# A change to a kernel

A Trainium2 kernel in Tile. Each change is traced through the code before it is run; then its result is given, and at the end why.

## The inputs

From the reference program:

~~~python
kernel_name = 'mk_adj_resnorm_d4_adj_512_0ef04c'
~~~

The reference program's inputs, by name, type and shape:

~~~text
x: float32 [128, 64, 512]
adj: float32 [128, 64, 64]
nodemask: bool [128, 64]
L0_gnn_W1: float32 [1024, 512]
L0_gnn_b1: float32 [1024]
L0_gnn_gamma: float32 [1024]
L0_gnn_beta: float32 [1024]
L0_gnn_W2: float32 [512, 1024]
L0_gnn_b2: float32 [512]
L1_gnn_w: float32 [512, 512]
L1_gnn_a: float32 [512]
L2_gnn_W1: float32 [512, 512]
L2_gnn_b1: float32 [512]
L2_gnn_W2: float32 [512, 512]
L2_gnn_b2: float32 [512]
L2_gnn_W3: float32 [512, 512]
L2_gnn_b3: float32 [512]
L3_gnn_W_qkv: float32 [512, 1536]
L3_gnn_W_out: float32 [512, 512]
L3_gnn_b_out: float32 [512]
~~~

## The kernel

This version passes the check below. Parts that the changes do not touch are left out, as marked.

~~~python
from contextlib import ExitStack, nullcontext
import concourse.bass as bass
import concourse.tile as tile
from concourse import mybir
from concourse.masks import make_identity
from concourse._compat import with_exitstack
FP = mybir.dt.float32
U8 = mybir.dt.uint8
AF = mybir.ActivationFunctionType
ALU = mybir.AluOpType
AX = mybir.AxisListType
P = 128
C = 64
D = 512
DH = 1024
HEADS = 8
G = 4
T = G * P
KD = D // P
Q = 256
EPS = 1e-5
BIG = 3.4028234663852886e38
TINY = 1.1754943508222875e-38
LA = LD = LG = 0.33
B11, B21, B22, T1, T2, T3, T4 = range(7)
ORDER = (B11, T1, T2, B21, T3, B22, T4)
RING = 20
# ... lines 28 to 56 left out
):
    nc = tc.nc
    NT = x.shape[0]
    NPAIR = NT // P
    NGRP = NPAIR // G
    SCALE = 64 ** -0.5
    const = ctx.enter_context(tc.tile_pool(name="const", bufs=1))
    wring = ctx.enter_context(tc.tile_pool(name="wring", bufs=RING))
    xp = ctx.enter_context(tc.tile_pool(name="xp", bufs=3))
    big = ctx.enter_context(tc.tile_pool(name="big", bufs=8))
    sp = ctx.enter_context(tc.tile_pool(name="sp", bufs=3))
    work = ctx.enter_context(tc.tile_pool(name="work", bufs=7))
    grp = ctx.enter_context(tc.tile_pool(name="grp", bufs=2))
    small = ctx.enter_context(tc.tile_pool(name="small", bufs=4))
    dram = ctx.enter_context(tc.tile_pool(name="dram", bufs=1, space=bass.MemoryType.DRAM))
    ps_acc = ctx.enter_context(tc.tile_pool(name="ps_acc", bufs=4, space=bass.MemoryType.PSUM))
    ps_gt = ctx.enter_context(tc.tile_pool(name="ps_gt", bufs=4, space=bass.MemoryType.PSUM))
    ident = const.tile([P, P], FP, name="ident")
    make_identity(nc, ident)
    ones = const.tile([P, P], FP, name="ones")
    nc.vector.memset(ones, 1.0)
    eps_t = const.tile([P, 1], FP, name="eps_t")
    nc.vector.memset(eps_t, EPS)
    identc = const.tile([P, C], FP, name="identc")
    nc.vector.tensor_add(identc, ident[:, 0:C], ident[:, C:P])
    def in_turn(*engines):
        stack = ExitStack()
        for e in engines:
            before = next((i for i in reversed(nc.cur_bb.bb.instructions) if i.engine == e), None)
            if before is not None:
                stack.enter_context(tc.issue_after(before))
        return stack
    PE, DVE, ACT, POOL, SP = (
# ... lines 90 to 93 left out
        def __init__(self, engine, kind):
            self.engine, self.kind = engine, kind
        def __getattr__(self, name):
            op = getattr(self.engine, name)
            if self.kind not in strict:
                return op
            def call(*args, **kwargs):
                with in_turn(self.kind):
                    return op(*args, **kwargs)
            return call
    ten, vec, act = Engine(nc.tensor, PE), Engine(nc.vector, DVE), Engine(nc.scalar, ACT)
    def load_group(q):
        g0 = q * 2 * G
        xg = xp.tile([P, G, D], FP, name=f"x_{q}", tag="x")
        xsrc = x[q * T : (q + 1) * T, :].rearrange("(p t) d -> t p d", t=P)
        atc = grp.tile([P, G, C], FP, name=f"atc_{q}", tag="atc", bufs=3)
# ... lines 110 to 114 left out
        else:
            load_adn(g)
            wb = grp.tile([P, G, C], FP, name=f"wb_{q}", tag="wb", bufs=1)
# ... lines 118 to 127 left out
    def load_adn(g):
        g0 = g["q"] * 2 * G
        g["adn"] = grp.tile([P, G, C], FP, name=f"adn_{g['q']}", tag="adn", bufs=2)
        nc.sync.dma_start(out=g["adn"], in_=adj[g0 : g0 + 2 * G].rearrange("(p g) i e -> (g i) p e", g=2))
    def load_atx(g):
        g0 = g["q"] * 2 * G
        atx = grp.tile([P, 2, C], FP, name=f"atx_{g['q']}", tag="atx", bufs=3)
        for h in range(2):
            nc.sync.dma_start(
                out=atx[h * C : (h + 1) * C],
                in_=adjT[g0 : g0 + 2 * G].rearrange("(a z) e i -> z e a i", z=4)[1 + h],
            )
        g["atx"] = atx
    def load_masks(g):
        q = g["q"]
        mj = grp.tile([P, 2, 2, C], U8, name=f"mj_{q}", tag="mj", bufs=3)
# ... lines 144 to 148 left out
        mr = grp.tile([P, G, C], U8, name=f"mr_{q}", tag="mr", bufs=3)
# ... lines 150 to 156 left out
    def load_row(src, n, name):
        t = const.tile([P, n], FP, name=name)
        nc.gpsimd.dma_start(out=t, in_=src.partition_broadcast(P))
        return t
    def load_col(src, n, name):
        t = const.tile([P, n], FP, name=name)
        nc.gpsimd.dma_start(out=t, in_=src.rearrange("(c p) -> p c", p=P))
        return t
    b1_bc = const.tile([P, DH], FP, name="b1_bc")
    ga_col = load_col(gamma, DH // P, "ga_col")
    be_col = load_col(beta, DH // P, "be_col")
    wa_bc = const.tile([P, D], FP, name="wa_bc")
    bw_bc = const.tile([P, D], FP, name="bw_bc")
    mcol = const.tile([P, NPAIR], FP, name="mcol")
    mi = const.tile([P, NPAIR], FP, name="mi")
    mcol8 = const.tile([P, NPAIR], U8, name="mcol8")
    mi8 = const.tile([P, NPAIR], U8, name="mi8")
    def load_masks_cols():
        nc.gpsimd.dma_start(out=mcol8, in_=mask_col)
        nc.gpsimd.dma_start(out=mi8, in_=mask_i)
    class Weight:
        def __init__(self, src, col0, name, halves=1, scaled=False):
            self.src, self.col0, self.name, self.halves, self.scaled = src, col0, name, halves, scaled
            self.kept = []
        def quad_src(self, u, k, n):
            r0, c0 = (u * 2 + k) * 2 * P, self.col0 + n * Q
            return self.src[r0 : r0 + 2 * P, c0 : c0 + Q].rearrange("(c p) n -> p c n", p=P)
        def tile(self, what, q, u):
            return wring.tile([P, 2, Q], FP, name=f"{self.name}{what}_{q}_{u}", tag="wq")
        def load(self, q, what, u):
            t = self.tile(f"w{what}", q, u)
            if what < 3 and not self.scaled:
                k, n = ((0, 0), (1, 0), (1, 1))[what]
                nc.sync.dma_start(out=t, in_=self.quad_src(u, k, n))
            else:
                nc.sync.dma_start(out=t, in_=self.kept[u][what])
            return t
        def load_quads(self, q=0):
            quads = []
            for u in range(self.halves):
                b = {}
                for k, n in ((0, 0), (1, 0), (0, 1), (1, 1)):
                    b[k, n] = self.tile(f"b{k}{n}", q, u)
                    nc.sync.dma_start(out=b[k, n], in_=self.quad_src(u, k, n))
                quads.append(b)
            return quads
        def make(self, quads):
            for got in self.making(quads):
                pass
            return got
        def making(self, quads):
            got = [[None] * self.halves for _ in range(7)]
            to_keep = []
            for u, b in enumerate(quads):
                t1, t2, t3, t4 = (self.tile(f"t{n}", 0, u) for n in range(1, 5))
# ... lines 212 to 220 left out
                for what, t in (whole | made if self.scaled else made).items():
                    kept[what] = dram.tile([P, 2, Q], FP, name=f"{self.name}k{what}_{u}", tag=f"{self.name}k{what}_{u}")
# ... lines 223 to 230 left out
        def load_raw(self):
            self.raw = []
            for u in range(self.halves):
                t = big.tile([P, 4, 2, Q], FP, name=f"{self.name}r_{u}", tag="big")
                for n, (k, m) in enumerate(((0, 0), (0, 1), (1, 1), (1, 0))):
                    nc.sync.dma_start(out=t[:, n], in_=self.quad_src(u, k, m))
                self.raw.append(t)
        def scale(self):
            self.quads = []
            for u, raw in enumerate(self.raw):
                s = big.tile([P, 4, 2, Q], FP, name=f"{self.name}s_{u}", tag="big")
# ... lines 242 to 251 left out
        def beta_times(self):
            bb = sp.tile([P, DH // P, P], FP, name="bb", tag="s")
            nc.gpsimd.tensor_copy(bb, be_col.unsqueeze(2).to_broadcast([P, DH // P, P]))
            ps = ps_acc.tile([P, 2, Q], FP, name="bwps", tag="acc")
# ... lines 256 to 268 left out
    w_g = [Weight(t, 0, f"gw{'abc'[n]}") for n, t in enumerate((gW1, gW2, gW3))]
# ... lines 270 to 273 left out
    class Stream:
        def __init__(self, uses):
# ... lines 276 to 286 left out
            self.uses = uses
        def pump(self, uses=None):
            end = len(self.todo) - uses if uses else 0
            while len(self.todo) > end and self.held + self.todo[0][3] <= RING:
# ... lines 291 to 300 left out
        def make(self, wt, q):
            if q == 0 and wt in self.to_make:
                with in_turn(DVE):
                    self.here[wt, 0] = wt.make(self.to_make.pop(wt))
        def make_half(self, wt):
            with in_turn(DVE):
                if wt in self.to_make:
                    self.half = wt.making(self.to_make.pop(wt))
                    next(self.half)
                else:
                    self.here[wt, 0] = next(self.half)
        def keep(self, wt):
            wt.make(by_pairs[wt])
            self.held -= 4 * wt.halves
            self.pump()
        def used(self, wt):
            self.held -= 4 if not wt.scaled else 0
            self.pump()
        def take(self, wt, q, what):
            self.pump()
            at = self.uses.index((wt, q))
            if what == ORDER[3] and at + 1 < len(self.uses):
                self.make(*self.uses[at + 1])
            if q == 0:
                self.make(wt, q)
            if q > 0:
                return self.here.pop((wt, q, what))
            return self.here[wt, q][what]
        def done(self, wt, q, what):
            if q > 0:
                self.held -= wt.halves
            else:
                self.held -= 2 if what == ORDER[0] else 1
            self.pump()
    def load_wa():
        a_bc = work.tile([P, D], FP, name="a_bc", tag="w")
        nc.gpsimd.dma_start(out=a_bc, in_=a.partition_broadcast(P))
        wr = []
        for c in range(KD):
            t = work.tile([P, D], FP, name=f"wr_{c}", tag="w")
            nc.sync.dma_start(out=t, in_=w[c * P : (c + 1) * P, :])
            wr.append(t)
        return a_bc, wr
    def make_wa(a_bc, wr):
        wa_col = small.tile([P, KD], FP, name="wa_col", tag="wa_col", bufs=1)
        for c in range(KD):
            vec.scalar_tensor_tensor(
                wr[c], wr[c], 1.0, a_bc, ALU.mult, ALU.mult, accum_out=wa_col[:, c : c + 1]
            )
        dg = work.tile([P, KD, P], FP, name="wa_diag", tag="w")
        for c in range(KD):
            vec.tensor_scalar_mul(dg[:, c, :], ident, wa_col[:, c : c + 1])
        return dg
    def spread_wa(dg):
        ps = ps_gt.tile([P, D], FP, name="wa_ps", tag="gt")
        ten.matmul(ps, ones, dg.rearrange("p c d -> p (c d)"), start=True, stop=True)
        act.copy(wa_bc, ps)
    def bcast(t, n):
        return t.unsqueeze(2).to_broadcast([P, n, C])
    def row2(t, c0):
        return t[:, c0 : c0 + Q].unsqueeze(1).to_broadcast([P, 2, Q])
    def rstd(mv, n, key, at=slice(None)):
        rs = small.tile([P, n], FP, name=f"rs_{key}", tag="rs")
        act.activation(rs[:, at], mv[:, at, 1], AF.Sqrt, bias=eps_t)
        vec.reciprocal(rs[:, at], rs[:, at])
        return rs
    def layer_norm(xg, key, pairs=range(G), late=()):
        mv = small.tile([P, G, 2], FP, name=f"mv_{key}", tag="mv")
        for p in pairs:
            st = small.tile([P, 6], FP, name=f"st_{key}_{p}", tag="st")
            vec.bn_stats(st, xg[:, p, :])
            vec.bn_aggr(mv[:, p, :], st)
        rs = rstd(mv, G, key, slice(pairs[0], pairs[-1] + 1))
        def scale(ps):
            for p in ps:
                vec.tensor_scalar(
                    xg[:, p, :], xg[:, p, :], mv[:, p, 0:1], rs[:, p : p + 1], ALU.subtract, ALU.mult
                )
        scale(p for p in pairs if p not in late)
        return lambda: scale(late)
    def graph_T(src, mat, dst, duo, key, both=False):
        ps = [ps_gt.tile([P, 4, 2, C], FP, name=f"gt_{key}_{duo}_{g}", tag="gt") for g in range(2)]
# ... lines 383 to 399 left out
    last_add = {}
    def newest(engine):
        return next(i for i in reversed(nc.cur_bb.bb.instructions) if i.engine == engine)
    def behind(key):
        return tc.issue_after(last_add[key]) if key in last_add else nullcontext()
    class Left:
        def __init__(self, key):
            self.key = key
            self.t = big.tile([P, KD, T], FP, name=f"aT_{key}", tag="big")
        def quad(self, m, k):
            return self.t[:, 2 * k : 2 * k + 2, m * Q : (m + 1) * Q]
        def sums(self):
            s = sp.tile([P, 3, 2, Q], FP, name=f"s_{self.key}", tag="s")
            s1, s2, s4 = (s[:, n] for n in range(3))
            s3 = self.quad(1, 0)
            vec.tensor_add(s1, s3, self.quad(1, 1))
            vec.tensor_sub(s2, s1, self.quad(0, 0))
            vec.tensor_sub(s3, self.quad(0, 0), s3)
            vec.tensor_sub(s4, self.quad(0, 1), s2)
            self.left = {
                B11: self.quad(0, 0), B21: self.quad(0, 1), B22: s4, T4: self.quad(1, 1),
                T1: s1, T2: s2, T3: s3,
            }
            return self
    def product(acc, lefts, wt_q, what, first, last, flipped):
        ws = stream.take(*wt_q, what)
        n_k = 2 * len(lefts)
# ... lines 427 to 439 left out
    def multiply(lefts, wt_q, dst, key, flipped=False, res=None, stops=(3,), then=None, held={}):
        acc = [ps_acc.tile([P, 2, Q], FP, name=f"{n}_{key}", tag="acc") for n in "ab"]
        def snap(ps, m, n, what):
            t = work.tile([P, 2, Q], FP, name=f"{what}_{key}", tag="w")
            last_add[f"{key}.{what}"] = (act.copy(t, ps) if res is None else vec.tensor_add(t, ps, res(m, n))).ins
            return t
        pa, pc = acc
        product(pa, lefts, wt_q, B11, True, False, flipped)
        s1 = snap(pa, 0, 0, "u1")
        if 1 in stops:
            yield
        product(pc, lefts, wt_q, T1, True, False, flipped)
        s5 = snap(pc, 1, 1, "u5")
        if 2 in stops:
            yield
        product(pa, lefts, wt_q, T2, False, False, flipped)
        s2 = snap(pa, 0, 1, "u2")
        last_add[f"{key}.p3"] = newest(PE)
        if 3 in stops:
            yield
        pb = ps_acc.tile([P, 2, Q], FP, name=f"c_{key}", tag="acc")
        product(pb, lefts, wt_q, B21, True, True, flipped)
        with behind(held.get(4)):
            vec.tensor_add(dst(0, 0), pb, s1)
        if then:
            then(0, 0, dst(0, 0))
        if 4 in stops:
            yield
        product(pa, lefts, wt_q, T3, False, False, flipped)
        last_add[f"{key}.d"] = vec.tensor_add(dst(1, 1), pa, s5).ins
        if then:
            then(1, 1, dst(1, 1))
        last_add[f"{key}.p5"] = newest(PE)
        if 5 in stops:
            yield
        product(pc, lefts, wt_q, B22, False, True, flipped)
        last_add[f"{key}.p6"] = newest(PE)
        with behind(held.get(6)):
            last_add[key] = vec.tensor_add(dst(0, 1), pc, s2).ins
        if then:
            then(0, 1, dst(0, 1))
        if 6 in stops:
            yield
        product(pa, lefts, wt_q, T4, False, True, flipped)
        last_add[f"{key}.p7"] = newest(PE)
        if then:
            then(1, 0, pa)
        elif res is None:
            act.copy(dst(1, 0), pa)
        else:
            vec.tensor_add(dst(1, 0), pa, res(1, 0))
    def whole(gen):
        for _ in gen:
            pass
    def nat(t):
        return lambda m, n: t[:, 2 * m : 2 * m + 2, n * Q : (n + 1) * Q]
    def turned(t):
        return lambda m, n: t[:, 2 * n : 2 * n + 2, m * Q : (m + 1) * Q]
    def along(dst, src):
        n, B = src.shape[1], 32
        vec.transpose(dst, bcast(src, n))
        for g in range(2):
            for b in range(2):
                here, there = (slice(g * C + k * B, g * C + (k + 1) * B) for k in (b, 1 - b))
                done = vec.transpose(
                    dst[there, :, b * B : (b + 1) * B], src[here].unsqueeze(2).to_broadcast([B, n, B])
                )
        return done
    def prepare(g):
        q, atc = g["q"], g["atc"]
        ht = grp.tile([P, G, C], FP, name=f"ht_{q}", tag="ht", bufs=1)
        vec.tensor_scalar(ht, atc, 0.0, None, ALU.not_equal)
        db = small.tile([P, 2, G], FP, name=f"db_{q}", tag="db")
        vec.reduce_sum(db[:, 1], ht, axis=AX.X)
        hn = grp.tile([P, 2, G, C], FP, name=f"hn_{q}", tag="hn", bufs=1)
        deg = small.tile([P, G], FP, name=f"deg_{q}", tag="deg")
        rowsum = small.tile([P, G], FP, name=f"rowsum_{q}", tag="rowsum")
        def by_rows():
            vec.tensor_scalar(hn[:, 0], g["adn"], 0.0, None, ALU.not_equal)
            vec.reduce_sum(deg, hn[:, 0], axis=AX.X)
            vec.reduce_sum(rowsum, g["adn"], axis=AX.X)
        inv = small.tile([P, 2, G], FP, name=f"inv_{q}", tag="inv")
        def inverse(dst, src):
            vec.tensor_scalar_max(dst, src, TINY)
            vec.reciprocal(dst, dst)
            vec.scalar_tensor_tensor(dst, src, 0.0, dst, ALU.is_gt, ALU.mult)
# ... lines 526 to 535 left out
        cs = small.tile([P, G], FP, name=f"cs_{q}", tag="cs")
        g["cs"], g["rowsum"] = cs, rowsum
        if q > 0:
            if q > 2:
                yield
            rb = grp.tile([P, G, C], FP, name=f"rb_{q}", tag="rb", bufs=1)
            with behind(f"wo_{q - 3}.d"):
                along(rb, inv[:, 0])
        hb = grp.tile([P, G, C], FP, name=f"hb_{q}", tag="hb", bufs=1)
        vec.tensor_mul(hb, ht, bcast(inv[:, 1], G))
        yield
        sm = grp.tile([P, G, C], FP, name=f"smat_{q}", tag="smat", bufs=2)
        s_ps = [ps_gt.tile([P, G, C], FP, name=f"sps_{q}_{h}", tag="gt") for h in range(2)]
# ... lines 549 to 559 left out
        if q == 0:
            yield
            d_ps = [ps_gt.tile([P, G], FP, name=f"dps_{q}_{h}", tag="gt") for h in range(2)]
# ... lines 563 to 577 left out
    def prepare_masks(g):
        q = g["q"]
        mj, mr = g["mj"], g["mr"]
        neg = grp.tile([P, 2, 2, C], FP, name=f"neg_{q}", tag="neg", bufs=1)
# ... lines 582 to 586 left out
        m2 = grp.tile([P, G, C], FP, name=f"m2_{q}", tag="m2", bufs=1)
# ... lines 588 to 593 left out
        g["neg"] = neg
    def shifted(g, key):
        with behind(key):
            for p in range(G):
                vec.tensor_add(g["x"][:, p, :], g["x"][:, p, :], gb3_bc)
            prepare_masks(g)
    def first_half(g):
        q, xg = g["q"], g["x"]
        pair = lambda p: xg[:, p, :]
        left = Left(f"l0_{q}")
        for duo in range(2):
# ... lines 605 to 607 left out
        h = [big.tile([P, 2, DH], FP, name=f"h_{q}_{m}", tag="big") for m in range(2)]
        for n in range(2):
# ... lines 610 to 618 left out
            if n == 0:
                st = small.tile([P, G, 2, 6], FP, name=f"sth_{q}", tag="sth", bufs=2)
# ... lines 621 to 634 left out
        for m in range(2):
            mv = small.tile([P, 2, 2], FP, name=f"mvh_{q}_{m}", tag="mvh")
# ... lines 637 to 645 left out
        for duo in range(2):
# ... lines 647 to 658 left out
        for left in lefts:
# ... lines 660 to 666 left out
        s4 = small.tile([P, G], FP, name=f"s4_{q}", tag="s4")
        for p in range(G):
            prod = work.tile([P, D], FP, name=f"xwa_{q}_{p}", tag="w")
# ... lines 670 to 672 left out
        e = grp.tile([P, G, C], FP, name=f"e_{q}", tag="e", bufs=1)
        along(e, s4)
        t = grp.tile([P, G, C], FP, name=f"t_{q}", tag="t", bufs=1)
# ... lines 676 to 681 left out
        tn = grp.tile([P, G, C], FP, name=f"tn_{q}", tag="tn", bufs=1)
# ... lines 683 to 685 left out
        den = small.tile([P, G], FP, name=f"den_{q}", tag="den")
        vec.reduce_sum(den, tn, axis=AX.X)
        vec.reciprocal(den, den)
        rd = grp.tile([P, G, C], FP, name=f"rd_{q}", tag="rd", bufs=1)
# ... lines 690 to 692 left out
        left = Left(f"l1_{q}")
        for duo in range(2):
# ... lines 695 to 699 left out
        last_add[f"l1s_{q}"] = next(
            i for i in reversed(nc.cur_bb.bb.instructions) if i.engine == DVE
        )
        y = big.tile([P, G, D], FP, name=f"y_{q}", tag="big")
        for _ in multiply([left], (w_l1, q), nat(y), f"l1w_{q}", stops=(5,)):
            yield "p1"
        for p in range(G):
            vec.scalar_tensor_tensor(
                xg[:, p, :], y[:, p, :], g["rowsum"][:, p : p + 1], xg[:, p, :], ALU.mult, ALU.add
            )
        rest = layer_norm(xg, f"l1_{q}", late=(2, 3))
# ... lines 711 to 714 left out
    def row_ratio(g, tn, at):
        n = tn.shape[1]
        ratio = small.tile([P, n], FP, name=f"ratio_{g['q']}_{at.start}", tag="ratio")
        vec.reduce_sum(ratio, tn, axis=AX.X)
        vec.reciprocal(ratio, ratio)
        vec.tensor_mul(ratio, ratio, g["rowsum"][:, at])
        return ratio
    def doubled(g):
        for p in range(G):
            vec.scalar_tensor_tensor(
                g["x"][:, p, :], g["x"][:, p, :], 2.0, b2_bc, ALU.mult, ALU.add
            )
    def constant(g):
        for p in range(G):
            vec.scalar_tensor_tensor(
                g["x"][:, p, :], bw_bc, g["cs"][:, p : p + 1], g["x"][:, p, :], ALU.mult, ALU.add
            )
    def rows_of(p, ts, quads, u0=0, u1=None, ps=None, ns=range(2)):
        if ps is None:
            ps = ps_acc.tile([P, 2, Q], FP, name=f"pp_{p}", tag="acc")
        us = range(len(ts))[u0:u1]
        for n in ns:
            for u in us:
                for c in range(KD):
                    ten.matmul(
                        ps[:, n, :], ts[u][:, c, p * P : (p + 1) * P], quads[u][c // 2, n][:, c % 2],
                        start=(n == 0 and u == 0 and c == 0), stop=(u == len(ts) - 1 and c == KD - 1),
                        skip_group_check=True,
                    )
        return ps
    def first_group(g):
        q, xg = g["q"], g["x"]
        pair = lambda p: xg[:, p, :]
        def stats(mv, st, at, src):
            vec.bn_stats(st, src)
            vec.bn_aggr(mv[:, at, :], st)
        def normed(dst, mv, rs, at):
            vec.tensor_scalar(dst, dst, mv[:, at, 0:1], rs[:, at : at + 1], ALU.subtract, ALU.mult)
        def root(mv, key):
            rs = small.tile([P, 2], FP, name=f"rs_{key}", tag="rs")
            act.activation(rs, mv[:, :, 1], AF.Sqrt, bias=eps_t)
            return rs
        left = Left("l0_0")
        for duo in range(2):
# ... lines 759 to 761 left out
        h = [big.tile([P, 2, DH], FP, name=f"h_0_{m}", tag="big") for m in range(2)]
        sth = small.tile([P, G, 2, 6], FP, name="sth_0", tag="sth", bufs=2)
        def hidden(p, n):
            ps = ps0 if p == n == 0 else rows_of(p, [left.t], by_pairs[w_1[n]])
            hp = h[p // 2][:, p % 2, n * D : (n + 1) * D]
            vec.scalar_tensor_tensor(
                hp, ps.rearrange("p n f -> p (n f)"), g["inv"][:, 0, p : p + 1], b1_bc[:, n * D : (n + 1) * D],
                ALU.mult, ALU.add,
            )
            act.activation(hp, hp, AF.Relu)
        def h_stats(p, n):
            vec.bn_stats(sth[:, p, n, :], h[p // 2][:, p % 2, n * D : (n + 1) * D])
        for p in range(G):
            hidden(p, 0)
# ... lines 776 to 780 left out
        for m in range(2):
            mv = small.tile([P, 2, 2], FP, name=f"mvh_0_{m}", tag="mvh")
# ... lines 783 to 798 left out
        for duo in range(2):
# ... lines 800 to 805 left out
        s4 = small.tile([P, G], FP, name="s4_0", tag="s4")
        e = grp.tile([P, G, C], FP, name="e_0", tag="e", bufs=1)
        t = grp.tile([P, G, C], FP, name="t_0", tag="t", bufs=1)
        tn = grp.tile([P, G, C], FP, name="tn_0", tag="tn", bufs=1)
        ratios = {}
        mvs = [small.tile([P, 2, 2], FP, name=f"mv_l0_0_{d}", tag="mvp") for d in range(2)]
        def out_of_2(p, ps):
            vec.scalar_tensor_tensor(
                pair(p), ps.rearrange("p n f -> p (n f)"), g["inv"][:, 0, p : p + 1], pair(p), ALU.mult, ALU.add
            )
            st = small.tile([P, 6], FP, name=f"st_l0_0_{p}", tag="st")
            stats(mvs[p // 2], st, p % 2, pair(p))
        def scored(d):
            rs = root(mvs[d], f"l0_0_{d}")
            vec.reciprocal(rs, rs)
            for p in range(2 * d, 2 * d + 2):
                normed(pair(p), mvs[d], rs, p % 2)
            for p in range(2 * d, 2 * d + 2):
                prod = work.tile([P, D], FP, name=f"xwa_0_{p}", tag="w")
                vec.scalar_tensor_tensor(
                    prod, pair(p), 1.0, wa_bc, ALU.mult, ALU.mult, accum_out=s4[:, p : p + 1]
                )
            at = slice(2 * d, 2 * d + 2)
            along(e[:, at], s4[:, at])
        def attention(d):
            at = slice(2 * d, 2 * d + 2)
            vec.tensor_add(t[:, at], e[:, at], bcast(s4[:, at], 2))
            act.activation(t[:, at], t[:, at], AF.Tanh, scale=0.125)
            vec.scalar_tensor_tensor(t[:, at], t[:, at], 0.1, t[:, at], ALU.mult, ALU.max)
            act.activation(t[:, at], t[:, at], AF.Exp, scale=8.0)
            vec.tensor_mul(tn[:, at], t[:, at], g["adn"][:, at])
            vec.tensor_mul(t[:, at], t[:, at], g["atc"][:, at])
            ratios[d] = row_ratio(g, tn[:, at], at)
# ... lines 839 to 845 left out
        ps = rows_of(2, hts, w2)
# ... lines 847 to 850 left out
        ps = rows_of(3, hts, w2, 0, 1)
# ... lines 852 to 855 left out
        left = Left("l1_0")
# ... lines 857 to 860 left out
        mvs = [small.tile([P, 2, 2], FP, name=f"mv_l1_0_{d}", tag="mvp") for d in range(2)]
        def out_of_l1(p):
            ps = rows_of(p, [left.t], by_pairs[w_l1])
            vec.scalar_tensor_tensor(
                pair(p), ps.rearrange("p n f -> p (n f)"), ratios[p // 2][:, p % 2 : p % 2 + 1], pair(p), ALU.mult, ALU.add
            )
            st = small.tile([P, 6], FP, name=f"st_l1_0_{p}", tag="st")
            stats(mvs[p // 2], st, p % 2, pair(p))
        def normed_l1(d):
            rs = root(mvs[d], f"l1_0_{d}")
            vec.reciprocal(rs, rs)
            for p in range(2):
                normed(pair(2 * d + p), mvs[d], rs, p)
# ... lines 874 to 888 left out
    def second_half(g):
        q, xg = g["q"], g["x"]
        pair = lambda p: xg[:, p, :]
        left = Left(f"l2_{q}")
        for duo in range(2):
            graph_T(pair, g["atc"], left.t, duo, f"l2_{q}")
        alone = q == 0 or q == NGRP - 1
        if alone:
            left.sums()
        yield "gt"
        if not alone:
            with behind(f"l0w10_{q + 1}.u2"):
                left.sums()
        h1 = Left(f"h1_{q}")
        def relu(m, n, src):
            for c in range(2):
                act.activation(
                    turned(h1.t)(m, n)[:, c], src[:, c], AF.Relu, bias=gb1_col[:, 2 * n + c : 2 * n + c + 1]
                )
        for _ in multiply([left], (w_g[0], q), turned(h1.t), f"l2a_{q}", flipped=True, then=relu if q == 0 else None):
            yield "l2a1"
        if q > 0:
            for c in range(KD):
                act.activation(h1.t[:, c, :], h1.t[:, c, :], AF.Relu, bias=gb1_col[:, c : c + 1])
        h1.sums()
        yield "l2a"
        g2 = big.tile([P, G, D], FP, name=f"g2_{q}", tag="big")
        for _ in multiply([h1], (w_g[1], q), nat(g2), f"l2b_{q}"):
            yield "l2b1"
        yield "l2b"
        adt = grp.tile([P, G, C], FP, name=f"adt_{q}", tag="adt", bufs=1)
        act.activation(adt, g["atc"], AF.Exp, scale=-1.0)
        g["adt"] = adt
        if alone:
            shifted(g, f"l2b_{q}")
        yield "gb3"
        h2 = Left(f"h2_{q}")
        for c2 in range(2):
            ps = [ps_gt.tile([P, 2, G, C], FP, name=f"gth2_{q}_{c2}_{h}", tag="gt") for h in range(2)]
            for c in range(2):
                for p in range(G):
                    for f in range(2):
                        for h in range(2):
                            rows, c0 = slice(h * C, (h + 1) * C), (2 * c2 + c) * P + f * C
                            ten.matmul(
                                ps[h][f * C : (f + 1) * C, c, p, :],
                                g2[rows, p, c0 : c0 + C], g["atc"][rows, p, :], start=True, stop=True,
                            )
            for c in range(2):
                k = 2 * c2 + c
                o = h2.t[:, k, :].rearrange("p (d h t) -> p d h t", d=2, h=2)
                for h in range(2):
                    act.activation(
                        o[:, :, h, :], ps[h][:, c].rearrange("p (d a) i -> p d (a i)", d=2),
                        AF.Relu, bias=gb2_col[:, k : k + 1],
                    )
        if not alone:
            shifted(g, f"l0w2_{q + 1}.u2")
        h2.sums()
        yield "gh"
        g3 = big.tile([P, G, D], FP, name=f"g3_{q}", tag="big")
        gen = multiply([h2], (w_g[2], q), nat(g3), f"l2c_{q}", stops=(3, 5),
            held={4: f"e_{q + 1}", 6: f"t_{q + 1}"})
        next(gen)
        yield "l2c1"
        next(gen)
        yield "l2c2"
        whole(gen)
        yield "l2c"
        for duo in range(2):
            pool, tag = (ps_acc, "acc") if q == 0 else (ps_gt, "gt")
            ps = [pool.tile([P, D], FP, name=f"agg_{q}_{duo}_{p}", tag=tag) for p in range(2)]
            for h in range(2):
                for p in range(2):
                    rows = slice(p * C, (p + 1) * C)
                    mat = g["atc"][rows, 2 * duo + p, :] if p == h else g["atx"][rows, duo, :]
                    ten.matmul(
                        ps[p][h * C : (h + 1) * C, :], mat, g3[rows, 2 * duo + h, :], start=True, stop=True
                    )
            last_add[f"agg_{q}.p"] = newest(PE)
            for p in range(2):
                xr = xg[:, 2 * duo + p, :]
                last_add[f"agg_{q}"] = vec.tensor_add(xr, ps[p], xr).ins
        yield "agg"
        with behind(f"wo_{q - 1}" if q > 0 else "l1s_1") if q < NGRP - 1 else nullcontext():
            layer_norm(xg, f"l2_{q}")
        left = Left(f"xT_{q}")
        for duo in range(2):
            ps = [ps_gt.tile([P, KD, 2, C], FP, name=f"xtp_{q}_{duo}_{h}", tag="gt") for h in range(2)]
            for c in range(KD):
                for p in range(2):
                    for h in range(2):
                        rows = slice(h * C, (h + 1) * C)
                        with behind("l1w_1.p6") if q == 0 else nullcontext():
                            ten.transpose(
                                ps[h][:, c, p, :], xg[rows, 2 * duo + p, c * P : (c + 1) * P], identc[rows]
                            )
            o = left.t[:, :, duo * Q : (duo + 1) * Q].rearrange("p c (a g i) -> p c a g i", a=2, g=2)
            for h in range(2):
                act.copy(o[:, :, :, h, :], ps[h])
        left.sums()
        yield "xT"
        qT = big.tile([P, KD, T], FP, name=f"qT_{q}", tag="big")
        for _ in multiply([left], (w_q, q), turned(qT), f"q_{q}", flipped=True, stops=(5,)):
            yield "q1"
        with behind(f"q_{q}"):
            vec.tensor_add(xg, xg, bo_bc.unsqueeze(1).to_broadcast([P, G, D]))
        yield "q"
        kT = big.tile([P, KD, T], FP, name=f"kT_{q}", tag="big")
        for _ in multiply([left], (w_k, q), turned(kT), f"k_{q}", flipped=True):
            yield "k1"
        yield "k"
        probs = [scores(g, duo, qT, kT) for duo in range(2)]
        yield "dots"
        v = big.tile([P, G, D], FP, name=f"v_{q}", tag="big")
        if q == NGRP - 1:
            yield from last_rows(g, probs, v, left)
            return
        for _ in multiply([left], (w_v, q), nat(v), f"v_{q}"):
            yield "v1"
        yield "v"
# ... lines 1010 to 1012 left out
        yield "soft"
        with behind(f"l0w10_{q + 2}" if q < NGRP - 2 else f"v_{q}"):
            softmax(g, 1, probs[1], (1,))
        yield "soft2"
        pts = [turn_probs(g, duo, probs[duo]) for duo in range(2)]
        yield "ptp"
        left = Left(f"oT_{q}")
        taken(0, attend(g, 0, pts[0], v), left)
        ps = attend(g, 1, pts[1], v)
        yield "pv"
# ... lines 1023 to 1029 left out
        for n in range(2):
            with behind(f"l2c_{q + 1}.p{5 + 2 * n}"):
                next(gen)
            yield f"o{n + 2}"
        whole(gen)
        yield "o"
        with behind(f"q_{q + 1}"):
            o = out[q * T : (q + 1) * T, :].rearrange("(p t) d -> t p d", t=P)
            layer_norm(xg, f"l3_{q}")
            nc.sync.dma_start(out=o, in_=xg)
        yield "ln3"
    def last_rows(g, probs, v, left):
        q, xg = g["q"], g["x"]
        o = out[q * T : (q + 1) * T, :].rearrange("(p t) d -> t p d", t=P)
        gen = multiply([left], (w_v, q), nat(v), f"v_{q}", stops=(3, 6))
        next(gen)
        yield "v1"
        steps = [[softmax_steps(g, duo, probs[duo], h2) for h2 in range(2)] for duo in range(2)]
        for n in range(2):
            for h2 in range(2):
                next(steps[0][h2])
        for n in range(2):
            next(steps[1][0])
        for h2 in range(2):
            next(steps[0][h2])
        next(gen)
        yield "v2"
        left = Left(f"oT_{q}")
        pts = turn_probs(g, 0, probs[0])
        whole(gen)
        yield "v"
        taken(0, attend(g, 0, pts, v), left)
        for n in range(2):
            next(steps[1][1])
        for h2 in range(2):
            next(steps[1][h2])
        yield "pv0"
        def projected(p, ps=None, n=None):
            return rows_of(p, [left.t], stream.here[w_o, q], ps=ps, ns=range(2) if n is None else (n,))
        def added(p, ps, n=None):
            cols = slice(0, D) if n is None else slice(n * Q, (n + 1) * Q)
            row = xg[:, p, cols]
            vec.tensor_add(row, ps.rearrange("p n f -> p (n f)")[:, cols], row)
        def written(p):
            layer_norm(xg, f"l3_{q}_{p}", (p,))
            nc.sync.dma_start(out=o[:, p], in_=xg[:, p])
        ps = projected(0)
        pts = turn_probs(g, 1, probs[1])
        added(0, ps)
        written(0)
        yield "o1"
        ps = projected(1, n=0)
        taken(1, attend(g, 1, pts, v), left)
        ps = projected(1, ps, n=1)
        added(1, ps)
        written(1)
        yield "pv1"
        added(2, projected(2))
        written(2)
        st = small.tile([P, 2, 6], FP, name="st_last", tag="st_last", bufs=1)
        ps = None
        for n in range(2):
            ps = projected(3, ps, n=n)
            added(3, ps, n)
            vec.bn_stats(st[:, n], xg[:, 3, n * Q : (n + 1) * Q])
        mv = small.tile([P, 1, 2], FP, name="mv_last", tag="mv_last", bufs=1)
        vec.bn_aggr(mv[:, 0, :], st.rearrange("p n s -> p (n s)"))
        rs = rstd(mv, 1, "last")
        vec.tensor_scalar(xg[:, 3], xg[:, 3], mv[:, 0, 0:1], rs[:, 0:1], ALU.subtract, ALU.mult)
        nc.sync.dma_start(out=o[:, 3], in_=xg[:, 3])
        yield "o"
    def softmax_steps(g, duo, ds, h2):
        d, key = ds[h2], f"{g['q']}_{duo}_{h2}"
        mx = small.tile([P, 8], FP, name=f"mx_{key}", tag="mx")
        vec.reduce_max(mx, d, axis=AX.X)
        yield
        vec.tensor_sub(d, d, bcast(mx, 8))
        act.activation(d, d, AF.Exp)
        yield
        sm = small.tile([P, 8], FP, name=f"sum_{key}", tag="sum")
        vec.reduce_sum(sm, d, axis=AX.X)
        vec.reciprocal(sm, sm)
        vec.tensor_mul(d, d, bcast(sm, 8))
        yield
    def scores(g, duo, qT, kT):
        q = g["q"]
        ps = [ps_gt.tile([P, 512], FP, name=f"dot_{q}_{duo}_{h2}", tag="gt") for h2 in range(2)]
        for hc in range(4):
            for gg in range(2):
                for p in range(2):
                    t0, c0 = (2 * duo + p) * P + gg * C, (2 * hc + gg) * C
                    for h2 in range(2):
                        rows = slice(h2 * C, (h2 + 1) * C)
                        ten.matmul(
                            ps[h2][p * C : (p + 1) * C, c0 : c0 + C],
                            qT[rows, hc, t0 : t0 + C],
                            kT[rows, hc, t0 : t0 + C],
                            start=True,
                            stop=True,
                        )
        ds = []
        for h2 in range(2):
            key = f"{q}_{duo}_{h2}"
            d = work.tile([P, 8, C], FP, name=f"sm_{key}", tag="w")
# ... lines 1134 to 1142 left out
        return ds
    def softmax(g, duo, ds, h2s):
        for h2 in h2s:
            whole(softmax_steps(g, duo, ds, h2))
    def turn_probs(g, duo, probs):
        q = g["q"]
        ps = [ps_gt.tile([P, HEADS, C], FP, name=f"ptp_{q}_{duo}_{p}", tag="gt") for p in range(2)]
        for h2 in range(2):
            for hc in range(4):
                for p in range(2):
                    rows = slice(p * C, (p + 1) * C)
                    ten.transpose(
                        ps[p][:, h2 * 4 + hc, :],
                        probs[h2][rows, 2 * hc : 2 * hc + 2, :].rearrange("p a j -> p (a j)"), identc[rows],
                    )
        pts = []
        for p in range(2):
            pt = work.tile([P, HEADS, C], FP, name=f"pt_{q}_{duo}_{p}", tag="w")
            vec.tensor_add(
                pt, ps[p], g["adt"][:, 2 * duo + p, :].unsqueeze(1).to_broadcast([P, HEADS, C])
            )
            pts.append(pt)
        return pts
    def attend(g, duo, pts, v):
        q = g["q"]
        ps = [ps_acc.tile([P, 4, 2, C], FP, name=f"pv_{q}_{duo}_{gg}", tag="acc") for gg in range(2)]
        for hc in range(4):
            for p in range(2):
                for h2 in range(2):
                    hd = 2 * hc + h2
                    for gg in range(2):
                        rows = slice(gg * C, (gg + 1) * C)
                        ten.matmul(
                            ps[gg][h2 * C : (h2 + 1) * C, hc, p, :],
                            v[rows, 2 * duo + p, hd * C : (hd + 1) * C],
                            pts[p][rows, h2 * 4 + hc, :],
                            start=True,
                            stop=True,
                        )
        return ps
    def taken(duo, ps, left):
        o4 = left.t[:, :, duo * Q : (duo + 1) * Q].rearrange("p c (a g i) -> p c a g i", a=2, g=2)
        for gg in range(2):
            act.mul(o4[:, :, :, gg, :], ps[gg], LA)
    start = """
        a0.c1 prep0 keep0 rest a0.w1a keep1 a0.w1b rows0 bw0 a0.c20 wa bw0 a0.c21 doubled0 constant0 rows1 a0.w20 keep2 wa
        a0.w21 prep1 a0.sc0 a0.w22 a0.ss0 a1.c1 a0.w23 doubled1 a0.w24 a0.c30 a0.sc1 a1.w1a1 a0.l10 a0.ss1 a0.l11 a1.w1a2
# ... lines 1190 to 1204 left out
    rest_last = "t.v1 t.v2 t.v t.pv0 t.o1 t.pv1 t.o".split()
    orders = {1: step_1, NGRP: step_last, NGRP + 1: rest_last}
    lag = {"a": 0, "b": 1, "t": 2}
    todo = []
    for what in start:
# ... lines 1210 to 1212 left out
        elif what[-1].isdigit():
            todo.append((what[:-1], int(what[-1]), None))
        else:
            todo.append((what, 0, None))
    n_start = len(todo)
    for step in range(1, NGRP + 2):
        for what in orders.get(step, order):
# ... lines 1220 to 1306 left out
):
# ... lines 1308 to 1310 left out
    N, C_, D_ = np.shape(x)
# ... lines 1312 to 1343 left out
    for name, v in ins.items():
        v = np.ascontiguousarray(v)
        arrays[f"in_{name}_dram"] = v
        args[name] = nc.dram_tensor(
            f"in_{name}_dram", v.shape, mybir.dt.from_np(v.dtype), kind="ExternalInput"
        ).ap()
    args["out"] = nc.dram_tensor("out_0_dram", (N * C, D), FP, kind="ExternalOutput").ap()
# ... lines 1351 to 1355 left out
~~~

## The check

Each version is built for the chip and then run in the instruction-level simulator with its race detector on. The run must end, and the outputs must be finite and agree with the reference within bounds. A version can fail by a data race, a semaphore race, a deadlock, NaN or inf, wrong values, a read of memory that it has not written, or a refusal by the build. The simulator fills memory that was never written with NaN and refuses most reads of bytes that still belong to an earlier tile. Tile gives a tile its slot at its first write; tiles of one tag take their slots in the order in which the code first writes them, while other ready work may be reordered; a deadlock over slots is found when the kernel is built. The race detector takes semaphore waits and drains, with what follows from them, as order. Queue order serves between TensorE's matmuls and transposes, except in the row-tile case below; on another engine it does not order a compute instruction's write after an earlier compute instruction's read, whatever the distance. It also counts as data races, when nothing orders them, two engines on one PSUM bank and 32-partition quadrant, reads included; two matmuls from different row tiles of one tiling mode into one bank and quadrant; and two Pool instructions in which different Q7 cores both read or both write the same 16 partitions, the cores being counted from each operand's start partition. A wait on an engine's compute instruction covers its earlier compute instructions. Most reads of SBUF or PSUM bytes last written under another tensor's name are refused, padding included.

## Change 1, to the kernel above

~~~diff
--- before.py
+++ after.py
@@ -730,7 +730,8 @@
                 g["x"][:, p, :], bw_bc, g["cs"][:, p : p + 1], g["x"][:, p, :], ALU.mult, ALU.add
             )
     def rows_of(p, ts, quads, u0=0, u1=None, ps=None, ns=range(2)):
-        if ps is None:
+        fresh = ps is None
+        if fresh:
             ps = ps_acc.tile([P, 2, Q], FP, name=f"pp_{p}", tag="acc")
         us = range(len(ts))[u0:u1]
         for n in ns:
@@ -738,7 +739,7 @@
                 for c in range(KD):
                     ten.matmul(
                         ps[:, n, :], ts[u][:, c, p * P : (p + 1) * P], quads[u][c // 2, n][:, c % 2],
-                        start=(n == 0 and u == 0 and c == 0), stop=(u == len(ts) - 1 and c == KD - 1),
+                        start=(fresh and n == ns[0] and u == 0 and c == 0), stop=(u == len(ts) - 1 and c == KD - 1),
                         skip_group_check=True,
                     )
         return ps
@@ -905,9 +906,9 @@
                 act.activation(
                     turned(h1.t)(m, n)[:, c], src[:, c], AF.Relu, bias=gb1_col[:, 2 * n + c : 2 * n + c + 1]
                 )
-        for _ in multiply([left], (w_g[0], q), turned(h1.t), f"l2a_{q}", flipped=True, then=relu if q == 0 else None):
+        for _ in multiply([left], (w_g[0], q), turned(h1.t), f"l2a_{q}", flipped=True, then=relu if alone else None):
             yield "l2a1"
-        if q > 0:
+        if not alone:
             for c in range(KD):
                 act.activation(h1.t[:, c, :], h1.t[:, c, :], AF.Relu, bias=gb1_col[:, c : c + 1])
         h1.sums()
@@ -919,7 +920,7 @@
         adt = grp.tile([P, G, C], FP, name=f"adt_{q}", tag="adt", bufs=1)
         act.activation(adt, g["atc"], AF.Exp, scale=-1.0)
         g["adt"] = adt
-        if alone:
+        if q == 0:
             shifted(g, f"l2b_{q}")
         yield "gb3"
         h2 = Left(f"h2_{q}")
@@ -938,13 +939,17 @@
                 k = 2 * c2 + c
                 o = h2.t[:, k, :].rearrange("p (d h t) -> p d h t", d=2, h=2)
                 for h in range(2):
-                    act.activation(
-                        o[:, :, h, :], ps[h][:, c].rearrange("p (d a) i -> p d (a i)", d=2),
-                        AF.Relu, bias=gb2_col[:, k : k + 1],
-                    )
+                    cols = ps[h][:, c].rearrange("p (d a) i -> p d (a i)", d=2)
+                    if q == NGRP - 1 and h == 1:
+                        vec.tensor_scalar(o[:, :, h, :], cols, gb2_col[:, k : k + 1], 0.0, ALU.add, ALU.max)
+                    else:
+                        act.activation(o[:, :, h, :], cols, AF.Relu, bias=gb2_col[:, k : k + 1])
         if not alone:
             shifted(g, f"l0w2_{q + 1}.u2")
         h2.sums()
+        if q == NGRP - 1:
+            last_add["h2s"] = newest(DVE)
+            shifted(g, "h2s")
         yield "gh"
         g3 = big.tile([P, G, D], FP, name=f"g3_{q}", tag="big")
         gen = multiply([h2], (w_g[2], q), nat(g3), f"l2c_{q}", stops=(3, 5),
@@ -985,7 +990,10 @@
                             )
             o = left.t[:, :, duo * Q : (duo + 1) * Q].rearrange("p c (a g i) -> p c a g i", a=2, g=2)
             for h in range(2):
-                act.copy(o[:, :, :, h, :], ps[h])
+                if q == NGRP - 1 and h == 1:
+                    vec.tensor_copy(o[:, :, :, h, :], ps[h])
+                else:
+                    act.copy(o[:, :, :, h, :], ps[h])
         left.sums()
         yield "xT"
         qT = big.tile([P, KD, T], FP, name=f"qT_{q}", tag="big")
@@ -1058,21 +1066,27 @@
         pts = turn_probs(g, 0, probs[0])
         whole(gen)
         yield "v"
-        taken(0, attend(g, 0, pts, v), left)
-        for n in range(2):
+        next(steps[1][1])
+        with in_turn(ACT):
+            taken(0, attend(g, 0, pts, v), left, both=True)
+        with in_turn(ACT):
             next(steps[1][1])
         for h2 in range(2):
             next(steps[1][h2])
         yield "pv0"
         def projected(p, ps=None, n=None):
             return rows_of(p, [left.t], stream.here[w_o, q], ps=ps, ns=range(2) if n is None else (n,))
-        def added(p, ps, n=None):
-            cols = slice(0, D) if n is None else slice(n * Q, (n + 1) * Q)
-            row = xg[:, p, cols]
-            vec.tensor_add(row, ps.rearrange("p n f -> p (n f)")[:, cols], row)
+        def added(p, ps):
+            row = xg[:, p]
+            vec.tensor_add(row, ps.rearrange("p n f -> p (n f)"), row)
         def written(p):
             layer_norm(xg, f"l3_{q}_{p}", (p,))
             nc.sync.dma_start(out=o[:, p], in_=xg[:, p])
+        st = small.tile([P, 2, 6], FP, name="st_last", tag="st_last", bufs=1)
+        def half(n, ps):
+            row = xg[:, 3, n * Q : (n + 1) * Q]
+            vec.tensor_add(row, ps[:, n], row)
+            vec.bn_stats(st[:, n], row)
         ps = projected(0)
         pts = turn_probs(g, 1, probs[1])
         added(0, ps)
@@ -1085,18 +1099,27 @@
         written(1)
         yield "pv1"
         added(2, projected(2))
-        written(2)
-        st = small.tile([P, 2, 6], FP, name="st_last", tag="st_last", bufs=1)
-        ps = None
+        ps = [projected(3, n=n) for n in range(2)]
+        mv = small.tile([P, 2, 2], FP, name="mv_last", tag="mv_last", bufs=1)
+        s2 = small.tile([P, 6], FP, name="st_last2", tag="st", bufs=4)
+        vec.bn_stats(s2, xg[:, 2])
+        vec.bn_aggr(mv[:, 0, :], s2)
+        rs = small.tile([P, 2], FP, name="rs_last", tag="rs_last", bufs=1)
+        act.activation(rs[:, 0:1], mv[:, 0:1, 1], AF.Sqrt, bias=eps_t)
+        half(0, ps[0])
+        vec.reciprocal(rs[:, 0:1], rs[:, 0:1])
+        vec.tensor_scalar(xg[:, 2], xg[:, 2], mv[:, 0, 0:1], rs[:, 0:1], ALU.subtract, ALU.mult)
+        nc.sync.dma_start(out=o[:, 2], in_=xg[:, 2])
+        half(1, ps[1])
+        vec.bn_aggr(mv[:, 1, :], st.rearrange("p n s -> p (n s)"))
+        act.activation(rs[:, 1:2], mv[:, 1:2, 1], AF.Sqrt, bias=eps_t)
+        vec.reciprocal(rs[:, 1:2], rs[:, 1:2])
         for n in range(2):
-            ps = projected(3, ps, n=n)
-            added(3, ps, n)
-            vec.bn_stats(st[:, n], xg[:, 3, n * Q : (n + 1) * Q])
-        mv = small.tile([P, 1, 2], FP, name="mv_last", tag="mv_last", bufs=1)
-        vec.bn_aggr(mv[:, 0, :], st.rearrange("p n s -> p (n s)"))
-        rs = rstd(mv, 1, "last")
-        vec.tensor_scalar(xg[:, 3], xg[:, 3], mv[:, 0, 0:1], rs[:, 0:1], ALU.subtract, ALU.mult)
-        nc.sync.dma_start(out=o[:, 3], in_=xg[:, 3])
+            cols = slice(n * Q, (n + 1) * Q)
+            vec.tensor_scalar(
+                xg[:, 3, cols], xg[:, 3, cols], mv[:, 1, 0:1], rs[:, 1:2], ALU.subtract, ALU.mult
+            )
+            (nc.sync, nc.scalar)[n].dma_start(out=o[:, 3, cols], in_=xg[:, 3, cols])
         yield "o"
     def softmax_steps(g, duo, ds, h2):
         d, key = ds[h2], f"{g['q']}_{duo}_{h2}"
@@ -1180,10 +1203,13 @@
                             stop=True,
                         )
         return ps
-    def taken(duo, ps, left):
+    def taken(duo, ps, left, both=False):
         o4 = left.t[:, :, duo * Q : (duo + 1) * Q].rearrange("p c (a g i) -> p c a g i", a=2, g=2)
         for gg in range(2):
-            act.mul(o4[:, :, :, gg, :], ps[gg], LA)
+            if both and gg == 1:
+                vec.tensor_scalar_mul(o4[:, :, :, gg, :], ps[gg], LA)
+            else:
+                act.mul(o4[:, :, :, gg, :], ps[gg], LA)
     start = """
         a0.c1 prep0 keep0 rest a0.w1a keep1 a0.w1b rows0 bw0 a0.c20 wa bw0 a0.c21 doubled0 constant0 rows1 a0.w20 keep2 wa
         a0.w21 prep1 a0.sc0 a0.w22 a0.ss0 a1.c1 a0.w23 doubled1 a0.w24 a0.c30 a0.sc1 a1.w1a1 a0.l10 a0.ss1 a0.l11 a1.w1a2
~~~

### Trace

1. The hunks, in order.
 - `rows_of`: `start` now needs `fresh` and `n == ns[0]`; ps_acc tiles `pp_{p}`, one bank each.
 - `second_half` relu: the fused `then=relu` also serves the last group; touches h1.t and `pa`.
 - `shifted`: for the last group it moves from before "gb3" to after `h2.sums()`, behind a new key "h2s"; touches x and neg/m2.
 - h2 evacuation: in the last group h == 1 goes to DVE (`tensor_scalar` add/max); ps_gt banks, h2.t.
 - xT evacuation: in the last group h == 1 goes to DVE `tensor_copy`; ps_gt, left.t.
 - `last_rows`, middle: `steps[1][1]` is advanced earlier; two `in_turn(ACT)` blocks; `taken(..., both=True)`.
 - `last_rows`, helpers: `added` loses `n`, `half` is new, `st_last` is named earlier.
 - `last_rows`, tail: two separate `pp_3` tiles, merged statistics, `mv_last` [P,2,2], `rs_last`, `st_last2` in tag "st", output of pair 3 in two DMAs.
 - `taken`: gg == 1 may go to DVE.

2. `rows_of` start flags. The tile is [P,2,256] fp32 = 2048 bytes, one bank.
 - Call with `ps=None, ns=range(2)`: `ns[0]` is 0, so start is true at n=0,u=0,c=0 only, as before.
 - `projected(1, n=0)`: fresh, start at c=0. `projected(1, ps, n=1)`: not fresh, so no start. The first matmul's start cleared the written bits of the whole bank in all four quadrants. The n=1 columns 256..511 are still clear, so c=0 overwrites and c=1..3 add. The Trainium skill's PSUM page states exactly that rule for groups on disjoint columns.
 - `projected(3, n=1)`: fresh with `ns=(1,)`, start true at n=1,c=0. Under the old condition `n == 0` this second tile would have had no start; the new one gives it. `ns` is a tuple or a range, so indexing is legal.
 - Could `first_group` pass its own `ps` with u=0? The printed `rows_of(3, hts, w2, 0, 1)` creates its tile, and `u0=0,u1=1` covers u=0. Its continuation is left out. A continuation at u=1 never had start. Nothing printed loses a needed start.

3. ps_acc slots in the tail (4): pv_0 pair, pp_0, pp_1, pv_1 pair, pp_2, pp_3, pp_3. At the fullest early point pp_1 and the two pv_1 tiles are live, with the fourth slot holding pp_0, whose reader `added(0, ps)` is traced earlier. Then pp_2 and both pp_3 tiles need three slots, while the pv_1 pair was read by `taken(1, ...)` and pp_1 by `added(1, ps)`, all earlier in the text. Every wait points backwards, so no cycle forms.

4. `half(n, ps)` reads `ps[:, n]`. For n=0 it reads columns 0..255 of the first tile, written by `ns=(0,)`; for n=1 columns 256..511 of the second, written by `ns=(1,)`. The unwritten halves are never read. While DVE reads the first bank PE may fill the second; these are two live tiles, hence two banks.

5. Fused relu for the last group. Calls: `then(0,0,dst)`, `then(1,1,dst)`, `then(0,1,dst)`, `then(1,0,pa)`. `turned(h1.t)(m,n)` is blocks 2n..2n+1, columns mQ..; the bias index `2 * n + c` equals the block number, as in the removed-path loop's `gb1_col[:, c : c + 1]`. Quadrant (1,0) is written by relu straight from `pa`, in place of `act.copy`. All four are covered once, and the later loop is skipped by `if not alone`. Is relu applied before a later sum reads the raw value? The sums use `s1`, `s5`, `s2` in work tiles and PSUM, not dst. Closed.

6. `shifted` for q = NGRP-1. The old call ran under `alone`; the new `q == 0` call leaves the last group to the later one, and `if not alone` skips it there. With more than one group, which the q+1 and q+2 scheduling assumes, it runs exactly once. `last_add["h2s"] = newest(DVE)` is set just before `behind`, and points at the last sub of `h2.sums()`. x is next used in `vec.tensor_add(xr, ps[p], xr)` at "agg", after "gh". The mask result `g["neg"]` is stored before "gh"; `scores` runs after "k". `prepare_masks` is partly left out, but neg and m2 (bufs=1) are only written later than before, after the previous group's readers in the text.

7. h2 on DVE. `cols` is [P,2,128] in PSUM, the output is [P,2,128] in SBUF with gaps, and the one tensor input is from PSUM. (x + gb2) max 0 equals Relu with that bias. The pointer scalar is fp32 [P,1], the second scalar an immediate. ps[0] and ps[1] are [P,2,4,64] fp32 = 2048 bytes each, so ACT and DVE sit in different banks. The PE writers of both are earlier, and Tile orders them by its semaphores. `h2.sums()` reads both engines' writes through tracked accesses.

8. xT on DVE. The output dims are p, c=4, a=2, i=64, three free dims; the source [P,4,2,64] is a separate bank. The passing `vec.tensor_add(pt, ps[p], ...)` uses patterns with as many dims as this view's neighbours, and the SBUF page gives an operand a 4-D layout. fp32 on both sides, start partition 0. Legal.

9. `taken(..., both=True)`. gg=0 goes through ACT and gg=1 through DVE, different banks; both multiply by LA. Destinations differ by 64-element blocks. PE reads left.t in `projected(0)` afterwards and has both as producers.

10. Softmax step counts. `steps[1][1]`: one `next` before `taken` (reduce_max), one after (sub, exp), then the third in `for h2`. `steps[1][0]`: two earlier, third there. All reach normalisation before `turn_probs(g, 1, probs[1])`. mx has four buffers for four tiles.

11. `in_turn(ACT)`. The first block ties the ACT multiply to the newest earlier ACT instruction, the second ties exp to that multiply. Both edges point back in program order. Could exp be needed by the multiply? The multiply needs pv_0, which needs pts from probs[0], whose steps ended before "v2". No cycle. PE instructions from `attend` are not on ACT and get no edge.

12. Tail statistics. `s2` is written by bn_stats, read by bn_aggr into mv[:,0]; sqrt writes rs[:,0:1], reciprocal and tensor_scalar follow. mv[:,1] comes from `st` once both halves are written. rs[:,1:2] is written before use. Tag "st" keeps bufs=4 and width 6. mv_last is 16 bytes, rs_last 8 bytes; growth is about one padded slot. `st_last` gets its slot only at its first write, in `half(0, ...)`.

13. Output. Pair 2 goes by `o[:, 2]`; pair 3 is cut into columns 0..255 by SP and 256..511 by ACT, disjoint in DRAM, each after its own `tensor_scalar`. A plain fp32 copy from ACT is HWDGE and needs no cast; 128 partitions with 1 KiB rows. All four pairs are written once: 0 and 1 by `written`, 2 and 3 here.

14. Weighing. No failure was reached. The riskiest new access is the DVE read of `ps[:, 1]` from a second `pp_3` tile; it is closed by `start=(fresh and n == ns[0] ...)`. What remains is the unseen `rows_of` callers in `first_group` and the total space. The forecast is a pass.

Verdict before the run: it passes the check (chance of passing: 88 in 100).

### Result

The version passed the check. It also gave the right result on a Trainium2 chip.

## Why change 1 passed

A near version read memory that it had not written, or went out of bounds:

~~~text
RuntimeError: Attempt to read data for psum tensor pp_3_26794 (id: 1274) accessed memory that's potentially conflicting with
  - pv_15_1_1_26730 (line 1190, id: 1271)
~~~

From that version to this one:

~~~diff
--- before.py
+++ after.py
@@ -731,5 +731,6 @@
             )
     def rows_of(p, ts, quads, u0=0, u1=None, ps=None, ns=range(2)):
-        if ps is None:
+        fresh = ps is None
+        if fresh:
             ps = ps_acc.tile([P, 2, Q], FP, name=f"pp_{p}", tag="acc")
         us = range(len(ts))[u0:u1]
@@ -739,5 +740,5 @@
                     ten.matmul(
                         ps[:, n, :], ts[u][:, c, p * P : (p + 1) * P], quads[u][c // 2, n][:, c % 2],
-                        start=(n == 0 and u == 0 and c == 0), stop=(u == len(ts) - 1 and c == KD - 1),
+                        start=(fresh and n == ns[0] and u == 0 and c == 0), stop=(u == len(ts) - 1 and c == KD - 1),
                         skip_group_check=True,
                     )
~~~

The easiest place to break is the second `pp_3` tile. `ps = [projected(3, n=n) for n in range(2)]` gives each half of pair 3 its own tile, so the `n=1` call opens a bank that no earlier `projected` call has started.

The near version kept `start=(n == 0 and u == 0 and c == 0)`. That is false for every matmul of the `n=1` call, so its group never started. The `ps_acc` tag has four slots, and by the printed order this tile likely reuses one of the `pv` pair. The message agrees: `pp_3_26794` conflicts with `pv_15_1_1_26730`.

This version has `fresh and n == ns[0]`, which starts the new tile at `n=1, c=0`. `fresh` also leaves `projected(1, ps, n=1)` without a start. There the `n=0` start already cleared the bank's bits, so columns 256 to 511 are overwritten and then added to.

The deciding rule is in the Trainium skill's PSUM page: a matmul without the first flag adds where the written bit is set and overwrites where it is clear. By that page, the last `attend` matmuls would leave bits set in columns 448 to 511 of the reused bank, so the near version would add stale data there on a chip (not run).

The trace in hindsight. The forecast was right. Step 2 decided it: it says of the second tile "Under the old condition `n == 0` this second tile would have had no start", which is the near version's failure. Step 14 names a read of the same tile as the riskiest access. Step 3's slot order agrees with the message's pair.

Step 8 is false where it says the passing add "uses patterns with as many dims as this view's neighbours". `pt` and `ps[p]` there are `[P, HEADS, C]`, two free dims, while the new copy has three (4, 2, 64).

The result settles the doubts about unseen `rows_of` callers in `first_group`, total space, and the moved `prepare_masks`. Steps 2 and 6 rested partly on left-out lines.

To carry over. When a split of one PSUM tile into several makes a later column range the first write of a new tile, check that the start flag follows the tile's first matmul, not a fixed index, and that continuations of an unfinished sum in an opened tile still get none.
